# A change to a kernel

A Trainium2 kernel in Tile. Each change is traced through the code before it is run; then its result is given, and at the end why.

## The inputs

From the reference program:

~~~python
kernel_name = 'mk_adj_resnorm_d2_adj_256_42c066'
~~~

The reference program's inputs, by name, type and shape:

~~~text
x: float32 [16, 1024, 256]
adj: float32 [16, 1024, 1024]
L0_gnn_W: float32 [256, 256]
L0_gnn_a1: float32 [256]
L0_gnn_a2: float32 [256]
L0_gnn_g1: float32 [1024]
L0_gnn_b1: float32 [1024]
L0_gnn_g2: float32 [1024]
L0_gnn_b2: float32 [1024]
L0_gnn_g3: float32 [256]
L0_gnn_b3: float32 [256]
L1_gnn_W: float32 [4, 256, 256]
L1_gnn_w1: float32 [4, 256]
L1_gnn_b1: float32 [4]
L1_gnn_w2: float32 [4, 256]
L1_gnn_b2: float32 [4]
L1_gnn_alpha: float32 [4]
L1_gnn_bias: float32 [4, 256]
~~~

## The kernel

This version passes the check below. Parts that the changes do not touch are left out, as marked.

~~~python
from contextlib import ExitStack
import concourse.bass as bass
import concourse.tile as tile
from concourse import mybir
from concourse.masks import make_identity
from concourse._compat import with_exitstack
F32 = mybir.dt.float32
BF16 = mybir.dt.bfloat16
F32R = mybir.dt.float32r
FP16 = mybir.dt.float16
I32 = mybir.dt.int32
U32 = mybir.dt.uint32
AF = mybir.ActivationFunctionType
ALU = mybir.AluOpType
AX = mybir.AxisListType
PSUM = bass.MemoryType.PSUM
P = 128
EPS = 1e-5
SLOPE = 0.2
E1 = 1.718281828459045
# ... lines 21 to 44 left out
):
    nc = tc.nc
    B, N, F = x.shape
    H = W.shape[0]
    K = N // P
    C = F // P
    HALF = 512
    NH = N // HALF
    KH = HALF // P
    cpool = ctx.enter_context(tc.tile_pool(name="cpool", bufs=1))
    dpool = ctx.enter_context(tc.tile_pool(name="dpool", bufs=1, space=bass.MemoryType.DRAM))
    ident = cpool.tile([P, P], F32, name="ident")
# ... lines 57 to 59 left out
    vecs = cpool.tile([P, P], F32, name="vecs")
    s3 = cpool.tile([P, C], F32, name="s3")
    t3 = cpool.tile([P, C], F32, name="t3")
    h_dram = [dpool.tile([P, C, N], F32, name=f"h_dram_{b}") for b in range(B)]
    wh_dram = [dpool.tile([P, K, F], F32, name=f"wh_dram_{b}") for b in range(B)]
# ... lines 65 to 71 stand in the diff
        def __init__(self):
            self.b = 0
            self.mark = cpool.tile([1, 1], F32, name="mark")
# ... lines 75 to 85 left out
    casts = Casts()
    F1, F2 = F + 1, F + 2
# ... lines 88 to 95 stand in the diff
    ones16 = cpool.tile([P, P], BF16, name="ones16")
    nc.vector.memset(ones16, 1.0)
    tri16 = cpool.tile([P, P], BF16, name="tri16")
# ... lines 99 to 109 left out
    with tc.tile_pool(name="ipool", bufs=1) as ipool:
# ... lines 111 to 121 left out
    W1s = cpool.tile([P, C, H, F], F32, name="W1s")
    bias1 = cpool.tile([P, H, F], F32, name="bias1")
    fb_bc = cpool.tile([P, 2 * H], F32, name="fb_bc")
    al_bc = cpool.tile([P, H], F32, name="al_bc")
# ... lines 126 to 132 stand in the diff
    nc.scalar.copy(ones_r, ones)
    def vectors1(wp, wps):
        for fc in range(C):
            nc.sync.dma_start(
                W1s[:, fc], W[:, fc * P : (fc + 1) * P, :].rearrange("h p o -> p h o")
# ... lines 138 to 152 left out
        mc = wp.tile([P, 2 * H], F32, name="mc")
        nc.vector.tensor_scalar(mc, pc, 1.0 / F, None, ALU.mult)
# ... lines 155 to 160 stand in the diff
        nc.sync.dma_start(fb_bc[:, 0:H], lb1.partition_broadcast(P))
        nc.sync.dma_start(fb_bc[:, H : 2 * H], lb2.partition_broadcast(P))
        nc.sync.dma_start(al_bc, alpha.partition_broadcast(P))
        nc.vector.tensor_scalar(om_bc, al_bc, -1.0, 1.0, ALU.mult, ALU.add)
        nc.vector.memset(neg1, -1.0)
    with ExitStack() as l0:
        mpool = l0.enter_context(tc.tile_pool(name="mpool", bufs=2))
        spool = l0.enter_context(tc.tile_pool(name="spool", bufs=1))
        qpool = l0.enter_context(tc.tile_pool(name="qpool", bufs=1))
# ... lines 170 to 177 left out
        F2 = F + 2
        FX = F2 + 2 * H
        with tc.tile_pool(name="apool", bufs=1) as apool, tc.tile_pool(
            name="aps", bufs=2, space=PSUM
        ) as aps, tc.tile_pool(name="aps_w", bufs=4, space=PSUM) as aps_w:
# ... lines 183 to 187 left out
            rows = apool.tile([P, P], F32, name="rows")
# ... lines 189 to 228 left out
            KK = 2
            for b in range(B):
                wx = apool.tile([P, K, FX], F32, tag="wx", name=f"wx_{b}", bufs=3)
                for kk in range(K // KK):
                    px = aps.tile([P, KK, C, P], F32, tag="px", name=f"px0_{b}_{kk}")
# ... lines 234 to 242 left out
                    for k in range(KK):
# ... lines 244 to 247 left out
                                start=(fc == 0), stop=(fc == C - 1),
                            )
# ... lines 250 to 256 stand in the diff
                    load_x(b + 6)
                if b == 1:
# ... lines 259 to 270 left out
        with tc.tile_pool(name="bpool", bufs=1) as bpool, tc.tile_pool(
            name="bps", bufs=2, space=PSUM
        ) as bps, tc.tile_pool(name="bps_t", bufs=2, space=PSUM) as bps_t:
# ... lines 274 to 446 left out
        with tc.tile_pool(name="wk", bufs=1) as wk, tc.tile_pool(
            name="ps_a", bufs=4, space=PSUM
        ) as ps_a, tc.tile_pool(name="ps_s", bufs=2, space=PSUM) as ps_s:
            mn3 = wk.tile([P, B * NH, C], F32, name="mn3")
# ... lines 451 to 470 left out
            def divisors(b):
# ... lines 472 to 479 left out
                rd[b] = wk.tile([P, N], F32, tag="rd", name=f"rd_{b}", bufs=2)
# ... lines 481 to 489 left out
            acc = {}
            def aggregate(b, hf, k):
                for oc in range(C):
                    if k == 0:
                        acc[b, hf, oc] = ps_a.tile([P, HALF], F32, tag="a", name=f"pa_{b}_{hf}_{oc}")
                    nc.tensor.matmul(
                        acc[b, hf, oc],
                        wh[b][:, k, oc * P : (oc + 1) * P],
                        ems[b, k][:, hf * HALF : (hf + 1) * HALF],
                        start=(k == 0),
                        stop=(k == K - 1),
                    )
            def store(b, hf):
# ... lines 503 to 520 stand in the diff
                    nc.sync.dma_start(h_dram[b], hb[b])
            for k in range(K):
# ... lines 523 to 525 left out
            for b in range(B):
                for n in range(NH * K):
# ... lines 528 to 538 left out
                        store(b, 0)
                    if n % 2 == 0 and b + 1 < B:
# ... lines 541 to 546 stand in the diff
                    load(b + 2)
            store(B - 1, NH - 1)
            mv3 = wk.tile([P, C, 2], F32, name="mv3")
            var3 = wk.tile([P, C], F32, name="var3")
            nc.vector.tensor_reduce(mv3[:, :, 0], mn3.rearrange("p n c -> p c n"), AX.X, ALU.add)
# ... lines 552 to 563 left out
    def dense(arm):
        for fc in range(C):
            nc.sync.dma_start(
                W1s[:, fc], W[:, fc * P : (fc + 1) * P, :].rearrange("h p o -> p h o")
            )
        mpool = arm.enter_context(tc.tile_pool(name="mpool", bufs=2))
        xpool = arm.enter_context(tc.tile_pool(name="xpool", bufs=2))
        h2pool = arm.enter_context(tc.tile_pool(name="h2pool", bufs=1))
# ... lines 572 to 580 stand in the diff
        ps_v = arm.enter_context(tc.tile_pool(name="ps_v", bufs=1, space=PSUM))
        ps_f = arm.enter_context(tc.tile_pool(name="ps_f", bufs=1, space=PSUM))
        ps_s = arm.enter_context(tc.tile_pool(name="ps_s", bufs=2, space=PSUM))
        class Graph:
            def __init__(self, b):
                self.b = b
                self.A, self.g, self.w = {}, {}, {}
# ... lines 588 to 598 stand in the diff
                )
                nc.vector.tensor_scalar(
                    hv, hv, s3[:, oc : oc + 1], t31[:, oc : oc + 1], ALU.mult, ALU.add
                )
                nc.vector.scalar_tensor_tensor(hv, m, 1.0, hv, ALU.min, ALU.max)
            def share(self, k):
                if k == 0:
                    self.pf = ps_f.tile([P, K, 2 * H], F32, tag="f", name=f"pf_{self.b}")
# ... lines 607 to 630 left out
            def scale(self, k):
                xk = self.x[:, k, :]
                nc.vector.tensor_scalar(
                    xk, xk, self.rs[:, 1, k : k + 1], self.rs[:, 2, k : k + 1], ALU.mult, ALU.add
                )
# ... lines 636 to 642 stand in the diff
                nc.vector.tensor_tensor(
# ... lines 644 to 646 left out
                f2 = self.f[:, :, H : 2 * H]
# ... lines 648 to 661 left out
            def total(self):
                b = self.b
                t = pk.tile([P, 4, F], F32, tag="hm", name=f"t_{b}", bufs=1)
# ... lines 665 to 667 left out
                px = ps_s.tile([P, F], F32, tag="s", name=f"pX_{b}")
                nc.tensor.matmul(px, ones, t[:, 0], start=True, stop=True)
                self.X = pk.tile([P, F], F32, tag="X", name=f"X_{b}", bufs=2)
# ... lines 671 to 717 left out
                ar = pk.tile([H * K, P], F32, tag="ar", name=f"ar_{self.b}", bufs=2)
# ... lines 719 to 721 left out
                self.A[h] = pk.tile([P, N], F32, tag="A", name=f"A_{self.b}_{h}", bufs=3)
# ... lines 723 to 763 left out
                self.sT = pk.tile([P, C, P], F32, tag="sT", name=f"sT_{self.nm}", bufs=3)
# ... lines 765 to 782 left out
                g.acc[pair] = pk.tile([P, 2, F], F32, tag="acc", name=f"acc_{nm}", bufs=5)
# ... lines 784 to 849 left out
        last, pv, ready = None, None, None
        for u, (g, h, hf) in enumerate(units):
# ... lines 852 to 886 left out
    with ExitStack() as l1:
        xpool = l1.enter_context(tc.tile_pool(name="x1pool", bufs=3))
        hpool = l1.enter_context(tc.tile_pool(name="hpool", bufs=1))
        pk = l1.enter_context(tc.tile_pool(name="pk", bufs=1))
        ps_u = l1.enter_context(tc.tile_pool(name="ps_u", bufs=3, space=PSUM))
        ps_t = l1.enter_context(tc.tile_pool(name="ps_t", bufs=1, space=PSUM))
        ps_v = l1.enter_context(tc.tile_pool(name="ps_v", bufs=2, space=PSUM))
        ps_s = l1.enter_context(tc.tile_pool(name="ps_s", bufs=2, space=PSUM))
        TW = P + 2 * H
        IW = pk.tile([P, C, TW], F32, name="IW")
        for oc in range(C):
            nc.vector.tensor_copy(IW[:, oc, 0:P], ident)
        nc.vector.tensor_copy(IW[:, :, P:TW], WW)
        QR = (H + 1) * QB
# ... lines 901 to 916 left out
        nc.vector.memset(bits[:, QB - 1 : QB], -float(1 << (QB - 1)))
        every = pk.tile([P, 1], I32, name="every")
        nc.vector.memset(every, (1 << QB) - 1)
# ... lines 920 to 935 stand in the diff
        add16 = pk.tile([P, K, NB + 1], BF16, name="add16")
        nc.vector.tensor_copy(add16, add)
        cols = pk.tile([P, K, NQ], FP16, name="cols")
        jj = pk.tile([P, K, NQ], I32, tag="pi", name="jj", bufs=1)
# ... lines 940 to 946 left out
        nc.vector.tensor_reduce(in16, ident.rearrange("p (r q) -> p r q", q=8), AX.X, ALU.add)
        in16h = pk.tile([P, 16], FP16, name="in16h")
# ... lines 949 to 959 stand in the diff
        nc.vector.memset(act, 0.0)
        lanes = pk.tile([P, 16, 8], FP16, name="lanes")
        for i in range(16):
            nc.vector.memset(lanes[:, i], float(i))
        wl = pk.tile([P, H, F], F32, tag="rw", name="wl", bufs=2)
# ... lines 965 to 980 stand in the diff
        class Lists:
            def __init__(self, b):
                self.b, self.rw = b, {}
# ... lines 984 to 990 stand in the diff
                for k in range(K):
                    for q in range(KH):
                        nc.tensor.matmul(
                            self.pc[:, k, q, :], self.rw[hf][:, q, k * P : (k + 1) * P],
                            add16[:, hf * KH + q, :], start=True, stop=True,
# ... lines 996 to 1003 stand in the diff
                    self.wd[:, :, hf * n : (hf + 1) * n].rearrange("p k (q n) -> p k q n", q=KH),
                    self.pc[:, :, :, 0:NB],
                )
                nc.vector.tensor_reduce(self.wl[:, hf], self.pc[:, :, :, NB], AX.X, ALU.add)
# ... lines 1008 to 1023 left out
            def placed(self):
# ... lines 1025 to 1029 left out
                self.hi = pk.tile([P, K, NQ], FP16, tag="hi", name=f"hi_{b}", bufs=1)
                nc.vector.tensor_tensor(self.hi, pp[:, 0:K, :], pi, ALU.subtract)
                nc.vector.tensor_copy(low[:, :, 0:NQ], pi)
            def low(self, part):
# ... lines 1034 to 1037 left out
                    self.B[hf] = pk.tile([P, KH * 6, 16, 8], FP16, tag="rw", name=f"B_{self.b}_{hf}", bufs=2)
                k0 = 2 * (part % 2)
                nc.vector.tensor_tensor(
                    self.B[hf][:, 6 * k0 : 6 * k0 + 12],
                    low[:, 2 * part : 2 * part + 2].rearrange("p k (g q) -> p (k g) q", q=8)
                    .unsqueeze(2).to_broadcast([P, 12, 16, 8]),
                    lanes.unsqueeze(1).to_broadcast([P, 12, 16, 8]), ALU.is_equal,
# ... lines 1045 to 1132 stand in the diff
            for i, (q, level) in enumerate(places):
                OF[q].append((name, i))
        class Chunk:
# ... lines 1136 to 1149 stand in the diff
                    out=self.xc[:, i, :], out_offset=None, in_=xe_dram[g.b % 2],
                    in_offset=bass.IndirectOffsetOnAxis(ap=g.l.ix[:, c : c + 1], axis=0),
                )
            def weigh(self):
                n, xc, g = self.n, self.xc, self.g
                q0, q1 = self.places[0][0], self.places[-1][0]
# ... lines 1156 to 1158 left out
                wi = flat.bitcast(I32)[:, a : a + (n - 1) * step + 1 : step]
                mi = pk.tile([P, n, QB], I32, tag="mi" + self.big, name=f"mi_{self.nm}", bufs=2)
                nc.vector.tensor_tensor(
                    mi, wi.unsqueeze(2).to_broadcast([P, n, QB]),
# ... lines 1163 to 1191 stand in the diff
                )
        class Graph:
            def __init__(self, b):
# ... lines 1195 to 1197 left out
                self.c = {name: Chunk(self, name) for name in CHUNKS}
            def load_h(self):
                b = self.b
                self.h = hpool.tile([P, C, N], F32, tag="h", name=f"h_{b}")
# ... lines 1202 to 1213 stand in the diff
            def exps(self, oc, hf):
                hv = self.h[:, oc, hf * HALF : (hf + 1) * HALF]
                self.m = pk.tile([P, HALF], F32, tag="hm", name=f"hm_{self.b}_{oc}_{hf}", bufs=2)
# ... lines 1217 to 1222 left out
            def elu(self, oc, hf):
                hv = self.h[:, oc, hf * HALF : (hf + 1) * HALF]
# ... lines 1225 to 1232 left out
            def residual(self, k):
                if k == 0:
                    self.fs = pk.tile([P, K, C, 2 * H], F32, tag="fs", name=f"fs_{self.b}", bufs=2)
                    self.mv = pk.tile([P, 2, K], F32, tag="mv", name=f"mv_{self.b}", bufs=2)
                xk = self.x[:, k, 0:F]
                nc.vector.tensor_tensor_reduce(
                    out=xk, in0=self.pz[k][:, :, 0:P], in1=xk.rearrange("p (c f) -> p c f", c=C),
                    scale=1.0, scalar=0.0,
# ... lines 1241 to 1264 left out
            def scale(self, k):
                xk = self.x[:, k, 0:F]
                nc.scalar.activation(
                    xk, xk, AF.Identity, bias=self.rs[:, 2, k : k + 1], scale=self.rs[:, 1, k : k + 1]
                )
# ... lines 1270 to 1276 stand in the diff
                )
                nc.vector.tensor_tensor(
                    self.f, self.f, fb_bc.unsqueeze(1).to_broadcast([P, K, 2 * H]), ALU.add
# ... lines 1280 to 1293 stand in the diff
                k = 4 * part
                nc.vector.tensor_tensor(
                    self.xs[:, 2 * part : 2 * part + 2], self.x[:, k : k + 2], self.x[:, k + 2 : k + 4], ALU.add
                )
            def total(self):
                px = self.px = ps_s.tile([1, F], F32, tag="s", name=f"pX_{self.b}")
# ... lines 1300 to 1318 stand in the diff
                    nc.tensor.matmul(
                        pu[0:QR, 0:F], c.w[:, k].rearrange("p h q -> p (h q)"), c.xc[:, k, 0:F],
                        start=(i == 0), stop=(i == len(OF[q]) - 1),
                    )
            def gather_last(self):
                self.pu = ps_s.tile([P, F], F32, tag="s", name=f"pul_{self.b}")
# ... lines 1325 to 1331 stand in the diff
                self.pt = ps_s.tile([P, C, H, QB], F32, tag="s", name=f"ptl_{self.b}")
                for fc in range(C):
                    nc.tensor.matmul(
                        self.pt[:, fc].rearrange("p h q -> p (h q)"),
# ... lines 1336 to 1338 left out
            def turned_last(self):
                self.sl = pk.tile([P, C, H, QB], F32, tag="sTl", name=f"sTl_{self.b}", bufs=2)
                nc.scalar.copy(self.sl, self.pt)
        HP = 2
        class Unit:
# ... lines 1344 to 1348 left out
            def gather(self, n):
                f, new = self.first, {(0, 0): (0, 1), (0, 1): (2,), (1, 1): (3, 4)}.get((self.hp, n), ())
                if (self.hp, n) == (0, 0):
                    f.pu = {}
                if new:
# ... lines 1354 to 1360 stand in the diff
                if self.hp == 0:
                    f.z = pk.tile([P, NB], F32, tag="z", name=f"z_{self.nm}", bufs=3)
                for i, n in ((0, 2), (2, 1)) if self.hp == 0 else ((3, 2),):
                    nc.vector.reciprocal(f.z[0:QR, i : i + n], f.pu[i, "sums"][0:QR, 0:n])
# ... lines 1365 to 1370 left out
            def turn(self):
                self.pt = ps_t.tile([P, NB, H, QB], F32, tag="t", name=f"pt_{self.nm}")
                for i in range(NB):
                    nc.tensor.matmul(
                        self.pt[:, i].rearrange("p h q -> p (h q)"),
                        self.first.s[0:QR, i, self.hp * P : (self.hp + 1) * P],
                        MX[0:QR].rearrange("p h q -> p (h q)"), start=True, stop=True,
                    )
            def turned(self):
                f, u = self.first, self.it
# ... lines 1381 to 1390 stand in the diff
                    for fc in range(C):
                        nc.tensor.matmul(
                            self.pv[:, hh, :], self.first.sT[:, fc, self.hp * HP + hh, :],
                            W1s[:, fc, self.hp * HP + hh, :],
# ... lines 1395 to 1404 left out
            def sum(self):
                g, it, nm, v = self.g, self.it, self.nm, self.v2
                if self.hp == 0:
                    g.acc = pk.tile([P, HP, F], F32, tag="acc", name=f"acc_{nm}", bufs=2)
# ... lines 1409 to 1414 left out
                self.mv = pk.tile([P, 2], F32, tag="omv", name=f"omv_{nm}", bufs=5)
# ... lines 1416 to 1443 left out
            def close(self):
                if self.hp == 1:
                    nc.scalar.activation(
                        self.o, self.o, AF.Identity, bias=self.rs[:, 2:3], scale=self.rs[:, 1:2]
# ... lines 1448 to 1454 stand in the diff
            'lh': -29, ('rw', 0): -29, ('rw', 1): -28, ('words', 0): -27, ('words', 1):
            -22, 'used': -20, 'places': -20, 'low': (-18, -18, -17, -16), 'high': (-19,
            -15), 'higher': -14, 'pick': -14, 'order': -11, 'lx': -23, 'spans': -12,
            'norm': -11, 'scale': (-11, -11), 'table': -9, 'spread': -10, 'total': -9,
# ... lines 1459 to 1474 stand in the diff
            def each(f, *n):
                return lambda: f(*n)
            def turned(n, f, then, *args):
                first[n] += [each(f, *args)]
# ... lines 1479 to 1510 left out
            for part in range(2):
                early[AT["scale"][part] + 1] += [each(g.halve, part)]
            turned(AT["total"], g.total, g.totalled)
            after[AT["total"] + 1] += [g.store_total]
# ... lines 1515 to 1522 stand in the diff
            return early, first, after, late
        graphs = [Graph(b) for b in range(B)]
# ... lines 1525 to 1603 left out
~~~

## The check

Each version is built for the chip and then run in the instruction-level simulator with its race detector on. The run must end, and the outputs must be finite and agree with the reference within bounds. A version can fail by a data race, a semaphore race, a deadlock, NaN or inf, wrong values, a read of memory that it has not written, or a refusal by the build. The simulator fills memory that was never written with NaN and refuses most reads of bytes that still belong to an earlier tile. Tile gives a tile its slot at its first write; tiles of one tag take their slots in the order in which the code first writes them, while other ready work may be reordered; a deadlock over slots is found when the kernel is built.

## Change 1, to the kernel above

~~~diff
--- before.py
+++ after.py
@@ -65,7 +65,7 @@
     th_dram = dpool.tile([B, N], F32, name="th_dram")
     ec_dram = dpool.tile([B, N], F32, name="ec_dram")
     u_dram = [dpool.tile([N // P, H, 125], F32, name=f"u_dram_{b}") for b in range(B)]
-    v_dram = [dpool.tile([N // P, H, 3], F32, name=f"v_dram_{b}") for b in range(B)]
+    v_dram = [dpool.tile([H, N // P, 3], F32, name=f"v_dram_{b}") for b in range(B)]
     a_dram = [dpool.tile([H, N], F32, name=f"a_dram_{b}") for b in range(B)]
     adj16 = [dpool.tile([N, N], BF16, name=f"adj16_{b}") for b in range(B)]
     class Casts:
@@ -88,8 +88,9 @@
     assert K == 8 and H == 4
     QB, NB = 25, 5
     NQ = K * NB + 1
-    LEVELS = [4] + [2] * 6 + [1] * (NQ - 7)
-    WB = F + 2 * H
+    LEVELS = [1] * (NQ - 1) + [3]
+    LO = 2
+    WB = F1 + 2 * H
     XW = WB + NQ
     FAINT = 1.0e-20
     xe_dram = [dpool.tile([N + 2, XW], F32, name=f"xe_dram_{i}") for i in range(2)]
@@ -126,7 +127,7 @@
     om_bc = cpool.tile([P, H], F32, name="om_bc")
     neg1 = cpool.tile([P, 1], F32, name="neg1")
     WW = cpool.tile([P, C, 2 * H], F32, name="WW")
-    xw = cpool.tile([P, B, K, 2 * H], F32, name="xw")
+    xw_dram = [dpool.tile([N, 2 * H], F32, name=f"xw_dram_{b}") for b in range(B)]
     ones = cpool.tile([P, P], F32, name="ones")
     nc.vector.memset(ones, 1.0)
     ones_r = cpool.tile([P, P], F32R, name="ones_r")
@@ -155,6 +156,9 @@
         nc.vector.tensor_tensor(
             WW, WW, mc.unsqueeze(1).to_broadcast([P, C, 2 * H]), ALU.subtract
         )
+    def shifted1():
+        nc.sync.dma_start(W1s[1:P, 0], W[:, 0 : P - 1, :].rearrange("h p o -> p h o"))
+        nc.sync.dma_start(W1s[:, 1], W[:, P - 1 : F - 1, :].rearrange("h p o -> p h o"))
     def parameters1():
         nc.sync.dma_start(bias1, bias.partition_broadcast(P))
         nc.vector.tensor_scalar(bias1, bias1, 1.0, None, ALU.add)
@@ -250,7 +254,7 @@
                         nc.vector.tensor_copy(wx[:, kk * KK + k, :], pw)
                 nc.sync.dma_start(wh_dram[b], wx[:, :, 0:F])
                 nc.vector.tensor_copy(eT[:, b], wx[:, :, F:F2])
-                nc.gpsimd.tensor_copy(xw[:, b], wx[:, :, F2:FX])
+                nc.sync.dma_start(xw_dram[b].rearrange("(k p) w -> p k w", p=P), wx[:, :, F2:FX])
                 if b % 3 == 1 and b < 12:
                     casts.behind(eT[0:1, b, 0, 0:1])
                 if b + 6 < B:
@@ -503,18 +507,21 @@
                 if hf == 0:
                     hb[b] = wk.tile([P, C, N], F32, tag="hb", name=f"hb_{b}", bufs=2)
                 half = slice(hf * HALF, (hf + 1) * HALF)
+                part = hb[b].rearrange("p c (k q) -> p c k q", k=K)[:, :, :, hf * P // 2 : (hf + 1) * P // 2]
                 n = b * NH + hf
                 sums3 = wk.tile([P, C], F32, tag="sums3", name=f"sums3_{b}_{hf}", bufs=2)
                 for oc in range(C):
                     nc.vector.tensor_tensor_reduce(
-                        out=hb[b][:, oc, half], in0=acc[b, hf, oc], in1=rd[b][:, half], scale=1.0,
+                        out=part[:, oc].rearrange("p k q -> p q k"),
+                        in0=acc[b, hf, oc].rearrange("p (q k) -> p q k", k=K),
+                        in1=rd[b][:, half].rearrange("p (q k) -> p q k", k=K), scale=1.0,
                         scalar=0.0, op0=ALU.mult, op1=ALU.add, accum_out=sums3[:, oc : oc + 1],
                     )
                 nc.vector.tensor_scalar(mn3[:, n, :], sums3, -1.0 / HALF, None, ALU.mult)
                 for oc in range(C):
-                    dist = wk.tile([P, HALF], BF16, tag="dist", name=f"dist_{b}_{hf}_{oc}", bufs=2)
+                    dist = wk.tile([P, K, P // 2], BF16, tag="dist", name=f"dist_{b}_{hf}_{oc}", bufs=2)
                     nc.scalar.activation(
-                        dist, hb[b][:, oc, half], AF.Square, bias=mn3[:, n, oc : oc + 1], scale=1.0,
+                        dist, part[:, oc], AF.Square, bias=mn3[:, n, oc : oc + 1], scale=1.0,
                         accum_out=sq3[:, n, oc : oc + 1],
                     )
                 if hf == NH - 1:
@@ -541,6 +548,8 @@
                         weights(b + 1, n // 2)
                     if n == 2 and b + 2 < B:
                         queries(b + 2)
+                    if n == 3 and b == 4:
+                        shifted1()
                 if b + 1 < B:
                     divisors(b + 1)
                 if b + 2 < B:
@@ -572,9 +581,9 @@
         def load1(b):
             xt = xpool.tile([P, K, F], F32, tag="x", name=f"x2_{b}")
             nc.sync.dma_start(xt, x[b].rearrange("(k p) f -> p k f", p=P))
-            ht = h2pool.tile([P, C, N], F32, tag="h", name=f"h2_{b}")
-            nc.sync.dma_start(ht, h_dram[b])
-            return xt, ht
+            xw = xpool.tile([P, K, 2 * H], F32, tag="xw", name=f"xw2_{b}")
+            nc.sync.dma_start(xw, xw_dram[b].rearrange("(k p) w -> p k w", p=P))
+            return xt, xw
         pk = arm.enter_context(tc.tile_pool(name="pk", bufs=1))
         ps_u = arm.enter_context(tc.tile_pool(name="ps_u", bufs=3, space=PSUM))
         ps_g = arm.enter_context(tc.tile_pool(name="ps_g", bufs=1, space=PSUM))
@@ -588,11 +597,18 @@
                 self.S, self.acc, self.mr = {}, {}, {}
             def load(self):
                 b = self.b
-                self.x, self.h = load1(b)
+                self.x, self.xw = load1(b)
+                self.h = h2pool.tile([P, C, N], F32, tag="hn", name=f"hn2_{b}")
                 self.mt = mask(mpool, b, "mt2")
                 self.mv = pk.tile([P, K, 2], F32, tag="mv", name=f"mv_{b}", bufs=2)
             def elu(self, oc):
                 hv = self.h[:, oc, :]
+                hp = h2pool.tile([P, N], F32, tag="h", name=f"h2_{self.b}_{oc}")
+                nc.sync.dma_start(hp, h_dram[self.b][:, oc])
+                nc.scalar.copy(
+                    hv.rearrange("p (q k) -> p q k", k=K),
+                    hp.rearrange("p (k q) -> p q k", k=K),
+                )
                 m = pk.tile([P, N], F32, tag="hm", name=f"hm_{self.b}_{oc}", bufs=1)
                 nc.scalar.activation(
                     m, hv, AF.Exp, bias=t3[:, oc : oc + 1], scale=s3[:, oc : oc + 1]
@@ -636,7 +652,7 @@
             def factors(self):
                 b = self.b
                 self.f = pk.tile([P, K, 2 * H], F32, tag="f", name=f"f_{b}", bufs=2)
-                nc.vector.tensor_tensor(self.f, self.pf, xw[:, b], ALU.add)
+                nc.vector.tensor_tensor(self.f, self.pf, self.xw, ALU.add)
                 nc.vector.tensor_tensor(
                     self.f, self.f, self.rs[:, 1].unsqueeze(2).to_broadcast([P, K, 2 * H]), ALU.mult
                 )
@@ -920,16 +936,19 @@
         add = pk.tile([P, K, NB + 1], F32, name="add")
         pick = pk.tile([P, NB, QB], F32, name="pick")
         nc.vector.tensor_tensor(
-            pick, ident[:, 0 : NB * QB].rearrange("p (n q) -> p n q", n=NB),
+            pick, ident[:, LO : LO + NB * QB].rearrange("p (q n) -> p n q", n=NB),
             bits.unsqueeze(1).to_broadcast([P, NB, QB]), ALU.mult,
         )
         nc.vector.tensor_reduce(add[:, 0, 0:NB], pick, AX.X, ALU.add)
         nc.vector.tensor_copy(
             add[:, 1:K, 0:NB], add[:, 0, 0:NB].unsqueeze(1).to_broadcast([P, K - 1, NB])
         )
+        rest = pk.tile([P, 3], F32, name="rest")
+        nc.vector.tensor_copy(rest[:, 0:LO], ident[:, 0:LO])
+        nc.vector.tensor_copy(rest[:, LO:3], ident[:, P - 1 : P])
         last = pk.tile([P, K, 3], F32, name="last")
         nc.vector.tensor_tensor(
-            last, ident[:, NB * QB : P].unsqueeze(1).to_broadcast([P, K, 3]),
+            last, rest.unsqueeze(1).to_broadcast([P, K, 3]),
             bits[:, 0 : 3 * K].rearrange("p (k q) -> p k q", q=3), ALU.mult,
         )
         nc.vector.tensor_reduce(add[:, :, NB], last, AX.X, ALU.add)
@@ -949,11 +968,11 @@
         nc.vector.tensor_copy(in16h, in16)
         far = pk.tile([P, 24], FP16, name="far")
         for i in range(24):
-            nc.vector.memset(far[:, i : i + 1], float(2048 + P + 16 * i))
-        rows = pk.tile([P, 9, 8], F32, name="rows")
+            nc.vector.memset(far[:, i : i + 1], float(2048 + 16 * i))
+        rows = pk.tile([P, 8, 8], F32, name="rows")
         nc.vector.memset(rows, float(N))
         nc.vector.memset(rows[0:1, 0:NB, :], float(N + 1))
-        nc.vector.memset(rows[0:1, 6, 0:1], float(N + 1))
+        nc.vector.memset(rows[0:1, NB, 0:1], float(N + 1))
         low = pk.tile([P, K, 48], FP16, name="low")
         nc.vector.memset(low, 99.0)
         act = pk.tile([P, K + 1, NQ], BF16, name="act")
@@ -965,16 +984,12 @@
         nc.sync.dma_start(wl, W[:, F - 1, :].partition_broadcast(P))
         for fc in range(C):
             nc.vector.tensor_tensor(W1s[:, fc], W1s[:, fc], wl, ALU.subtract)
-        nc.sync.dma_start(W1s[P - 1 : P, C - 1], bias1[0:1])
-        FW = 1 + 2 * H
-        fws = [pk.tile([P, K, FW + NQ], F32, name=f"fw_{i}") for i in range(2)]
-        for i in range(2):
-            nc.vector.memset(fws[i][:, :, 0:1], 1.0)
+        nc.sync.dma_start(W1s[0:1, 0], bias1[0:1])
         xr = [pk.tile([1, XW], F32, name=f"xr_{i}") for i in range(2)]
         for i in range(2):
-            nc.vector.memset(xr[i][:, F - 1 : F], float(N) / E1)
-            nc.vector.memset(xr[i][:, F : F + H], 0.0)
-            nc.vector.memset(xr[i][:, F + H : WB], FAINT)
+            nc.vector.memset(xr[i][:, 0:1], float(N) / E1)
+            nc.vector.memset(xr[i][:, F : F1 + H], 0.0)
+            nc.vector.memset(xr[i][:, F1 + H : WB], FAINT)
             nc.vector.tensor_copy(
                 xr[i].bitcast(I32)[:, WB:XW], every[0:1].to_broadcast([1, NQ])
             )
@@ -984,7 +999,7 @@
             def load_rows(self, hf):
                 self.rw[hf] = pk.tile([P, KH, N], BF16, tag="rw", name=f"rw_{self.b}_{hf}", bufs=2)
                 nc.sync.dma_start(
-                    self.rw[hf], adj16[self.b].rearrange("(q p) j -> p q j", p=P)[:, hf * KH : (hf + 1) * KH]
+                    self.rw[hf], adj16[self.b].rearrange("(p q) j -> p q j", q=K)[:, hf * KH : (hf + 1) * KH]
                 )
             def words(self, hf):
                 self.pc = ps_s.tile([P, K, KH, NB + 1], F32, tag="s", name=f"pc_{self.b}_{hf}")
@@ -996,8 +1011,8 @@
                         )
             def worded(self, hf):
                 if hf == 0:
-                    self.fw = fws[self.b % 2]
-                    self.wd = self.fw.bitcast(I32)[:, :, FW : FW + NQ]
+                    self.wt = pk.tile([P, K, NQ], F32, tag="wd", name=f"wd_{self.b}", bufs=2)
+                    self.wd = self.wt.bitcast(I32)
                     self.wl = pk.tile([P, 2, K], F32, tag="wl", name=f"wl_{self.b}", bufs=2)
                 n = KH * NB
                 nc.scalar.copy(
@@ -1045,88 +1060,74 @@
                 )
             def high(self, part):
                 if part == 0:
-                    self.A = pk.tile([P, 8, K, NQ], FP16, tag="hA", name=f"hA_{self.b}", bufs=1)
+                    self.A = pk.tile([P, 8, K, NQ - 1], FP16, tag="hA", name=f"hA_{self.b}", bufs=1)
                 for i in range(4 * part, 4 * part + 4):
                     nc.vector.scalar_tensor_tensor(
-                        self.A[:, i], self.hi, float(2048 + 16 * i), cols, ALU.is_equal, ALU.mult
+                        self.A[:, i], self.hi[:, :, 0 : NQ - 1], float(2048 + 16 * i),
+                        cols[:, :, 0 : NQ - 1], ALU.is_equal, ALU.mult,
                     )
             def higher(self):
-                b = self.b
-                a1 = self.A1 = pk.tile([P, 8, K, 8], FP16, tag="hA1", name=f"hA1_{b}", bufs=1)
-                a2 = self.A2 = pk.tile([P, 16, K], FP16, tag="hA2", name=f"hA2_{b}", bufs=1)
-                for i in range(8):
-                    nc.vector.scalar_tensor_tensor(
-                        a1[:, i], self.hi[:, :, 0:8], float(2048 + P + 16 * i), cols[:, :, 0:8],
-                        ALU.is_equal, ALU.mult,
-                    )
-                nc.vector.tensor_tensor(
-                    a2, self.hi[:, :, 0].unsqueeze(1).to_broadcast([P, 16, K]),
-                    far[:, 8:24].unsqueeze(2).to_broadcast([P, 16, K]), ALU.is_equal,
-                )
-                nc.vector.tensor_tensor(
-                    a2, a2, cols[:, :, 0].unsqueeze(1).to_broadcast([P, 16, K]), ALU.mult
+                q = NQ - 1
+                a2 = self.A2 = pk.tile([P, 24, K], FP16, tag="hA2", name=f"hA2_{self.b}", bufs=1)
+                nc.vector.tensor_tensor(
+                    a2, self.hi[:, :, q].unsqueeze(1).to_broadcast([P, 24, K]),
+                    far.unsqueeze(2).to_broadcast([P, 24, K]), ALU.is_equal,
+                )
+                nc.vector.tensor_tensor(
+                    a2, a2, cols[:, :, q].unsqueeze(1).to_broadcast([P, 24, K]), ALU.mult
                 )
             def pick(self):
-                po = self.po = ps_s.tile([P, 408], F32, tag="s", name=f"po_{self.b}")
-                for g in range(NB + 3):
-                    q0 = (0, 8, 16, 24, 32, 0, 40, 0)[g]
-                    out = po[:, (64 * g if g < 7 else 392) : (64 * (g + 1) if g < 6 else (392 if g == 6 else 408))]
+                po = self.po = ps_s.tile([P, 344], F32, tag="s", name=f"po_{self.b}")
+                for g in range(NB + 1):
                     for k in range(K):
-                        if g < 5:
-                            mv = self.A[:, :, k, q0 : q0 + 8].rearrange("p a q -> p q a")
-                        elif g == 5:
-                            mv = self.A1[:, :, k, :].rearrange("p a q -> p q a")
-                        elif g == 6:
-                            mv = self.A[:, :, k, NQ - 1]
+                        if g < NB:
+                            out = po[:, 64 * g : 64 * (g + 1)]
+                            mv = self.A[:, :, k, 8 * g : 8 * g + 8].rearrange("p a q -> p q a")
                         else:
-                            mv = self.A2[:, :, k]
+                            out, mv = po[:, 320:344], self.A2[:, :, k]
                         nc.tensor.matmul(
-                            out, self.B[k // KH][:, 6 * (k % KH) + q0 // 8].rearrange("p r q -> p (r q)"), mv,
+                            out, self.B[k // KH][:, 6 * (k % KH) + g].rearrange("p r q -> p (r q)"), mv,
                             start=(k == 0), stop=(k == K - 1),
                         )
             def picked(self):
                 b, po = self.b, self.po
-                t = pk.tile([P, 6, 8, 8], F32, tag="hm", name=f"ptt_{b}", bufs=2)
-                V = pk.tile([P, 9, 8], FP16, tag="V", name=f"V_{b}", bufs=1)
-                nc.vector.tensor_tensor(
-                    t, po[:, 0:384].rearrange("p (g q a) -> p g q a", g=6, q=8),
-                    in8.unsqueeze(1).unsqueeze(3).to_broadcast([P, 6, 8, 8]), ALU.mult,
+                t = pk.tile([P, NB, 8, 8], F32, tag="hm", name=f"ptt_{b}", bufs=2)
+                V = pk.tile([P, 8, 8], FP16, tag="V", name=f"V_{b}", bufs=1)
+                nc.vector.tensor_tensor(
+                    t, po[:, 0:320].rearrange("p (g q a) -> p g q a", g=NB, q=8),
+                    in8.unsqueeze(1).unsqueeze(3).to_broadcast([P, NB, 8, 8]), ALU.mult,
                 )
                 with nc.allow_low_precision(reason="one whole number and zeros"):
-                    nc.vector.tensor_reduce(V[:, 0:6], t.rearrange("p g q a -> p g a q"), AX.X, ALU.add)
-                nc.vector.tensor_scalar(V[:, 6], po[:, 384:392], in8[:, 0:1], None, ALU.mult)
+                    nc.vector.tensor_reduce(
+                        V[:, 0:NB], t.rearrange("p g q a -> p g a q"), AX.X, ALU.add
+                    )
                 nc.vector.tensor_scalar(
-                    V[:, 7:9].rearrange("p g a -> p (g a)"), po[:, 392:408], in8[:, 0:1], None, ALU.mult
-                )
-                self.E = pk.tile([P, 9, 8, 16], FP16, tag="E", name=f"E_{b}", bufs=1)
+                    V[:, NB:8].rearrange("p g a -> p (g a)"), po[:, 320:344], in8[:, 0:1], None, ALU.mult
+                )
+                self.E = pk.tile([P, 8, 8, 16], FP16, tag="E", name=f"E_{b}", bufs=1)
                 nc.vector.tensor_tensor(
                     self.E.rearrange("p g a r -> p (g a) r"),
-                    V.rearrange("p g a -> p (g a)").unsqueeze(2).to_broadcast([P, 72, 16]),
-                    in16h.unsqueeze(1).to_broadcast([P, 72, 16]), ALU.mult,
+                    V.rearrange("p g a -> p (g a)").unsqueeze(2).to_broadcast([P, 64, 16]),
+                    in16h.unsqueeze(1).to_broadcast([P, 64, 16]), ALU.mult,
                 )
             def order(self):
-                self.pl = ps_s.tile([P, 9, 8], F32, tag="s", name=f"pl_{self.b}")
-                for g in range(9):
+                self.pl = ps_s.tile([P, 8, 8], F32, tag="s", name=f"pl_{self.b}")
+                for g in range(8):
                     nc.tensor.matmul(
                         self.pl[:, g], self.E[:, g].rearrange("p a r -> p (a r)"), in8h,
                         start=True, stop=True,
                     )
             def indices(self):
-                self.ix = pk.tile([P, 72], U32, tag="ix", name=f"ix_{self.b}", bufs=2)
+                self.ix = pk.tile([P, 64], U32, tag="ix", name=f"ix_{self.b}", bufs=2)
                 nc.vector.tensor_tensor(
                     self.ix, self.pl.rearrange("p g q -> p (g q)"),
                     rows.rearrange("p g q -> p (g q)"), ALU.add,
                 )
         def index(q, level):
-            if level == 0:
-                return q if q < NQ - 1 else 48
-            return 40 + q if level == 1 else 56 + 8 * (level - 2)
-        CHUNKS = {"l": [(NQ - 1, 0)]}
+            return q if q < NQ - 1 else NQ - 1 + 8 * level
+        CHUNKS = {"l": [(NQ - 1, level) for level in range(LEVELS[-1])]}
         for u in range(K):
             CHUNKS[u] = [(NB * u + i, 0) for i in range(NB)]
-        CHUNKS["m"] = [(i, 1) for i in range(NB)]
-        CHUNKS["n"] = [(0, 2), (0, 3)]
-        CHUNKS["o"] = [(NB, 1), (NB + 1, 1)]
         assert sum(len(c) for c in CHUNKS.values()) == sum(LEVELS)
         OF = {q: [] for q in range(NQ)}
         for name, places in CHUNKS.items():
@@ -1136,14 +1137,14 @@
             def __init__(self, g, name):
                 self.g, self.nm, self.places = g, f"{g.b}_{name}", CHUNKS[name]
                 self.n = len(self.places)
-                self.big = "5" if self.n > 2 else "2"
+                self.big = str(self.n)
                 self.u = K if name == "l" else self.places[0][0] // NB
             def fetch(self, i):
                 g = self.g
                 if i == 0:
                     self.xc = pk.tile(
                         [P, self.n, XW], F32, tag="xc" + self.big, name=f"xc_{self.nm}",
-                        bufs=6 if self.n > 2 else 3,
+                        bufs=6 if self.n == NB else 2,
                     )
                 c = index(*self.places[i])
                 nc.gpsimd.indirect_dma_start(
@@ -1163,29 +1164,24 @@
                     ibits.unsqueeze(1).to_broadcast([P, n, QB]), ALU.bitwise_and,
                 )
                 w = self.w = pk.tile(
-                    [P, n, H + 1, QB], F32, tag="w" + self.big, name=f"w_{self.nm}", bufs=4
+                    [P, n, H + 1, QB], F32, tag="w" + self.big, name=f"w_{self.nm}", bufs=4 if n == NB else 2
                 )
                 nc.scalar.copy(w[:, :, H, :], mi)
                 A = g.A[self.u]
                 if self.u == K:
-                    nc.vector.memset(w[:, 0, 0:H, QB - 1 : QB], 0.0)
+                    nc.vector.memset(w[:, :, 0:H, QB - 1 : QB], 0.0)
                     nc.vector.tensor_tensor(
-                        w[:, 0, 0:H, 0 : 3 * K].rearrange("p h (k q) -> p h k q", q=3),
-                        A.rearrange("p k h q -> p h k q"),
-                        xc[:, 0, F : F + H].unsqueeze(2).unsqueeze(3).to_broadcast([P, H, K, 3]),
-                        ALU.mult,
+                        w[:, :, 0:H, 0 : 3 * K], A.unsqueeze(1).to_broadcast([P, n, H, 3 * K]),
+                        xc[:, :, F1 : F1 + H].unsqueeze(3).to_broadcast([P, n, H, 3 * K]), ALU.mult,
                     )
                 else:
-                    i0 = q0 % NB
-                    av = A.rearrange("p h (n q) -> p n h q", n=NB)
-                    av = av[:, i0 : i0 + n] if q0 != q1 else av[:, i0 : i0 + 1].to_broadcast([P, n, H, QB])
                     nc.vector.tensor_tensor(
-                        w[:, :, 0:H, :], av,
-                        xc[:, :, F : F + H].unsqueeze(3).to_broadcast([P, n, H, QB]), ALU.mult,
+                        w[:, :, 0:H, :], A.rearrange("p h (n q) -> p n h q", n=NB),
+                        xc[:, :, F1 : F1 + H].unsqueeze(3).to_broadcast([P, n, H, QB]), ALU.mult,
                     )
                 nc.vector.tensor_tensor(
                     w[:, :, 0:H, :], w[:, :, 0:H, :],
-                    xc[:, :, F + H : WB].unsqueeze(3).to_broadcast([P, n, H, QB]), ALU.max,
+                    xc[:, :, F1 + H : WB].unsqueeze(3).to_broadcast([P, n, H, QB]), ALU.max,
                 )
                 nc.vector.tensor_tensor(
                     w[:, :, 0:H, :], w[:, :, 0:H, :], mi.unsqueeze(2).to_broadcast([P, n, H, QB]), ALU.mult
@@ -1202,12 +1198,18 @@
                 nc.sync.dma_start(self.h, h_dram[b])
             def load_x(self):
                 b = self.b
-                self.x = xpool.tile([P, K, F], F32, tag="x", name=f"x1_{b}")
-                nc.sync.dma_start(self.x, x[b].rearrange("(k p) f -> p k f", p=P))
+                self.xf = xpool.tile([P, K, WB], F32, tag="x", name=f"x1_{b}")
+                self.x = self.xf[:, :, 1:F1]
+                nc.vector.memset(self.xf[:, :, 0:1], 1.0)
+                nc.sync.dma_start(self.x, x[b].rearrange("(p k) f -> p k f", k=K))
+                self.xw = pk.tile([P, K, 2 * H], F32, tag="xw", name=f"xw_{b}", bufs=2)
+                nc.sync.dma_start(self.xw, xw_dram[b].rearrange("(p k) w -> p k w", k=K))
             def rows(self, u):
                 if u == K:
-                    self.A[u] = pk.tile([P, K, H, 3], F32, tag="Al", name=f"A_{self.b}_l", bufs=2)
-                    nc.sync.dma_start(self.A[u], v_dram[self.b].partition_broadcast(P))
+                    self.A[u] = pk.tile([P, H, 3 * K], F32, tag="Al", name=f"A_{self.b}_l", bufs=2)
+                    nc.sync.dma_start(
+                        self.A[u], v_dram[self.b].rearrange("h k q -> h (k q)").partition_broadcast(P)
+                    )
                 else:
                     self.A[u] = pk.tile([P, H, NB * QB], F32, tag="A", name=f"A_{self.b}_{u}", bufs=3)
                     nc.sync.dma_start(self.A[u], u_dram[self.b][u].partition_broadcast(P))
@@ -1270,7 +1272,7 @@
             def factors(self):
                 b = self.b
                 self.f = pk.tile([P, K, 2 * H], F32, tag="f", name=f"f_{b}", bufs=2)
-                nc.vector.tensor_tensor(self.f, self.fs[:, :, 0], xw[:, b], ALU.add)
+                nc.vector.tensor_tensor(self.f, self.fs[:, :, 0], self.xw, ALU.add)
                 nc.vector.tensor_tensor(self.f, self.f, self.fs[:, :, 1], ALU.add)
                 nc.vector.tensor_tensor(
                     self.f, self.f, self.rs[:, 1].unsqueeze(2).to_broadcast([P, K, 2 * H]), ALU.mult
@@ -1280,14 +1282,18 @@
                 )
             def raised(self):
                 b, f2 = self.b, self.f[:, :, H : 2 * H]
-                nc.scalar.activation(self.l.fw[:, :, 1 : 1 + H], f2, AF.Exp)
-                nc.scalar.activation(self.l.fw[:, :, 1 + H : FW], f2, AF.Exp, scale=SLOPE)
+                nc.scalar.activation(self.xf[:, :, F1 : F1 + H], f2, AF.Exp)
+                nc.scalar.activation(self.xf[:, :, F1 + H : WB], f2, AF.Exp, scale=SLOPE)
                 self.e = pk.tile([P, K, H], F32, tag="e", name=f"e_{b}", bufs=2)
                 nc.scalar.activation(self.e, self.f[:, :, 0:H], AF.Exp, scale=1.0 - SLOPE)
+                self.e2 = pk.tile([P, H, K], F32, tag="e2", name=f"e2_{b}", bufs=2)
+                nc.scalar.copy(self.e2, self.e.rearrange("p k h -> p h k"))
             def table(self):
-                rows = xe_dram[self.b % 2][0:N, :].rearrange("(k p) w -> p k w", p=P)
-                nc.sync.dma_start(rows[:, :, 0 : F - 1], self.x[:, :, 0 : F - 1])
-                nc.sync.dma_start(rows[:, :, F - 1 : XW], self.l.fw)
+                rows = xe_dram[self.b % 2][0:N, :]
+                nc.sync.dma_start(
+                    rows.rearrange("(k p) w -> p k w", p=P)[:, :, WB:XW], self.l.wt
+                )
+                nc.sync.dma_start(rows.rearrange("(p k) w -> p k w", k=K)[:, :, 0:WB], self.xf)
             def halve(self, part):
                 if part == 0:
                     self.xs = pk.tile([P, 4, F], F32, tag="xs", name=f"xs_{self.b}", bufs=1)
@@ -1300,19 +1306,26 @@
                 for k in range(4):
                     nc.tensor.matmul(px, ones[:, 0:1], self.xs[:, k], start=(k == 0), stop=(k == 3))
             def totalled(self):
-                nc.scalar.mul(xr[self.b % 2][:, 0 : F - 1], self.px[:, 0 : F - 1], 1.0 / E1)
+                nc.scalar.mul(xr[self.b % 2][:, 1:F], self.px[:, 0 : F - 1], 1.0 / E1)
             def store_total(self):
                 nc.sync.dma_start(xe_dram[self.b % 2][N + 1 : N + 2, :], xr[self.b % 2])
             def spread(self):
-                self.pb = ps_s.tile([K * H, P], F32, tag="s", name=f"pA_{self.b}")
-                nc.tensor.transpose(self.pb, self.e.rearrange("p k h -> p (k h)"), ident)
+                self.pb = ps_s.tile([K * H, 2, P], F32, tag="s", name=f"pA_{self.b}")
+                nc.tensor.transpose(self.pb[:, 0], self.e.rearrange("p k h -> p (k h)"), ident)
+                nc.tensor.transpose(self.pb[:, 1], self.e2.rearrange("p h k -> p (h k)"), ident)
             def spreaded(self):
+                n = NB * QB
                 self.ar = pk.tile([K * H, P], F32, tag="ar", name=f"ar_{self.b}", bufs=2)
-                nc.scalar.copy(self.ar, self.pb)
+                nc.scalar.copy(
+                    self.ar[:, 0:n].rearrange("p (n q) -> p q n", n=NB),
+                    self.pb[:, 0, LO : LO + n].rearrange("p (q n) -> p q n", n=NB),
+                )
+                nc.scalar.copy(self.ar[:, n : n + LO], self.pb[:, 1, 0:LO])
+                nc.scalar.copy(self.ar[:, n + LO : P], self.pb[:, 1, P - 1 : P])
             def store_rows(self):
                 n = NB * QB
                 nc.sync.dma_start(u_dram[self.b].rearrange("k h q -> (k h) q"), self.ar[:, 0:n])
-                nc.sync.dma_start(v_dram[self.b].rearrange("k h q -> (k h) q"), self.ar[:, n:P])
+                nc.sync.dma_start(v_dram[self.b].rearrange("h k q -> (h k) q"), self.ar[:, n:P])
             def gather(self, pu, q):
                 for i, (name, k) in enumerate(OF[q]):
                     c = self.c[name]
@@ -1325,7 +1338,7 @@
                 self.gather(self.pu, NQ - 1)
             def gathered(self):
                 z = pk.tile([P, 1], F32, tag="zl", name=f"zl_{self.b}", bufs=2)
-                nc.vector.reciprocal(z[0:QR], self.pu[0:QR, F - 1 : F])
+                nc.vector.reciprocal(z[0:QR], self.pu[0:QR, 0:1])
                 self.s = pk.tile([P, F], F32, tag="sl", name=f"sl_{self.b}", bufs=1)
                 nc.vector.tensor_scalar(self.s[0:QR], self.pu[0:QR, 0:F], z[0:QR], None, ALU.mult)
             def turn_last(self):
@@ -1354,7 +1367,7 @@
                     pu = ps_u.tile([P, 2, F], F32, tag="u", name=f"pu_{self.nm}_{new[0]}")
                 for i in new:
                     f.pu[i] = pu[:, i - new[0]]
-                    f.pu[i, "sums"] = pu[:, :, F - 1]
+                    f.pu[i, "sums"] = pu[:, :, 0]
                     self.g.gather(f.pu[i], NB * self.it + i)
             def invert(self):
                 f = self.first
@@ -1381,10 +1394,12 @@
                 if self.hp == 0:
                     f.sT = pk.tile([P, C, H, P], F32, tag="sT", name=f"sT_{self.nm}", bufs=2)
                 nc.scalar.copy(
-                    f.sT[:, self.hp, :, 0 : NB * QB].rearrange("p h (n q) -> p n h q", n=NB), self.pt
+                    f.sT[:, self.hp, :, LO : LO + NB * QB].rearrange("p h (q n) -> p n h q", n=NB), self.pt
                 )
                 if self.hp == 1:
-                    nc.scalar.copy(f.sT[:, :, :, NB * QB : P], self.g.sl[:, :, :, 3 * u : 3 * u + 3])
+                    sl = self.g.sl[:, :, :, 3 * u : 3 * u + 3]
+                    nc.scalar.copy(f.sT[:, :, :, 0:LO], sl[:, :, :, 0:LO])
+                    nc.scalar.copy(f.sT[:, :, :, P - 1 : P], sl[:, :, :, LO:3])
             def linear(self):
                 self.pv = ps_v.tile([P, HP, F], F32, tag="v", name=f"pv_{self.nm}")
                 for hh in range(HP):
@@ -1448,7 +1463,7 @@
                     )
             def store(self):
                 if self.hp == 1:
-                    nc.sync.dma_start(out[self.g.b, self.it * P : (self.it + 1) * P, :], self.o)
+                    nc.sync.dma_start(out[self.g.b].rearrange("(p k) f -> p k f", k=K)[:, self.it, :], self.o)
         NU = K * (H // HP)
         EARLY = 30
         AT = {
@@ -1459,16 +1474,10 @@
             'mean': (-17, -14), 'elu': (-26, -25, -24, -23), 'turn': (-22, -21, -19,
             -19, -18, -17, -15, -15), 'gather': -4, 'turn last': 0,
         }
-        FETCH = {
-            'l': (-7,), 0: (-7, -6, -6, -6, -6), 'm': (-6, -6, -5, -5, -4), 'n': (-4,
-            -4), 1: (-4, -3, -3, -3, -3), 'o': (-2, -2), 2: (-1, -1, 0, 0, 0), 3: (1, 1,
-            1, 1, 2), 4: (2, 3, 3, 3, 3), 5: (3, 4, 4, 4, 5), 6: (5, 5, 6, 6, 7), 7: (7,
-            8, 8, 8, 10),
-        }
-        WEIGH = {
-            'l': -5, 0: -3, 'm': -2, 'n': -1, 1: 0, 'o': 0, 2: 2, 3: 4, 4: 6, 5: 8, 6:
-            10, 7: 12,
-        }
+        FETCH = {u: (2 * u - 6,) * 3 + (2 * u - 5,) * 2 for u in range(K)}
+        FETCH['l'] = (-7,) * 3
+        WEIGH = {u: 2 * u - 2 for u in range(1, K)}
+        WEIGH.update({'l': -5, 0: -3})
         def side(g):
             early, first, after, late = ({n: [] for n in range(-EARLY, NU)} for _ in range(4))
             lists = g.l
@@ -1515,8 +1524,7 @@
             for name, c in g.c.items():
                 for i, n in enumerate(FETCH[name]):
                     after[n] += [each(c.fetch, i)]
-                if name in ("l", 0) or isinstance(name, int):
-                    after[WEIGH[name] - 2] += [each(g.rows, c.u)]
+                after[WEIGH[name] - 2] += [each(g.rows, c.u)]
                 late[WEIGH[name]] += [c.weigh]
             turned(AT["gather"], g.gather_last, g.gathered)
             turned(AT["turn last"], g.turn_last, g.turned_last)
~~~

### Trace

1. Hunks in order.
- `v_dram` becomes [H, 8, 3].
- `LEVELS` becomes forty 1s and a 3; `LO` = 2; `WB` = 265; `XW` = 306.
- SBUF `xw` becomes DRAM `xw_dram`, written from `wx`.
- New `shifted1` reloads `W1s`, called at b = 4, n = 3.
- `store` writes `hb` through the permuted view `part`.
- Dense arm: loads `xw`, un-permutes `h` through `hp`.
- `pick`, `rest`, `last`: new column map.
- `far` values change, `rows` reshaped; bias row moves to `W1s[0:1, 0]`; `fws` removed; `xr` columns shift.
- `load_rows` uses "(p q)"; words go to the new tile `wt`, tag "wd".
- `high` to `indices`: groups 9 to 8; `po` 344 columns; chunks m, n, o removed.
- `Chunk`: tags "xc5", "xc3", "w5", "w3"; columns from `F1`.
- `load_x`: `xf` [P, K, WB], rows "(p k)".
- `raised`, `table`, `totalled`, `spread`, `spreaded`, `store_rows`, sums column 0, `turned`, output store.
- `FETCH`, `WEIGH` regenerated.

2. Is the node order consistent? The new order is node = p·8 + k. `part[:, oc]` is [p, k, q] at address k·128 + hf·64 + q. The source column in the half is q·8 + k, so node = (hf·64 + q)·8 + k. Node 9 (hf 0, q 1, k 1) lands at address 129; node 1023 lands at 7·128 + 127 = 1023. Block k of `h` thus holds node p·8 + k at column p, matching `x[b].rearrange("(p k) f -> p k f")`. `xw_dram` is written in natural row order and read "(p k)". The output store writes `[:, self.it, :]` of "(p k)". The dense copy maps address k·128 + q back to q·8 + k. All four agree; the statistics are sums over the same 512 nodes.

3. Is the `W1s` shift right? `xf` column 0 is 1.0 and column c holds feature c − 1. `shifted1` puts W rows 0..126 in partitions 1..127 of chunk 0 and rows 127..254 in chunk 1, so row c is W[c − 1]. Row 0 keeps earlier data through the subtraction of `wl` and is then replaced by `bias1[0:1]`; it was written by `vectors1`, so the read is of written bytes. Feature 255 sits in column 256, outside `c.xc[:, k, 0:F]`, and is carried by the `wl` subtraction. The loop reaches b = 4, since x is [16, 1024, 256] and so B = 16. `dense` reloads the unshifted `W1s` at its top. Whether the dense arm is traced before or after `l1` is in lines left out.

4. Are all columns of `xe_dram` rows written? `table` writes 0:265 from `xf` and 265:306 from `wt`. In `xf`: column 0 by memset, 1:257 by the DMA, 257:261 and 261:265 by `raised`. `xr`: 0 by memset, 1:256 by `totalled`, 256:261 zero, 261:265 `FAINT`, 265:306 `every`. No gap. The two DMAs touch disjoint columns. The words use "(k p)" because `rw[:, q, k * P : (k + 1) * P]` indexes column j naturally, while `xf` uses "(p k)"; both land on row = node. In `wt`, `worded` fills columns 0:20 and 20:40; column 40 is written in lines left out, through `self.wd`, which keeps its name and 41-column shape.

5. Does the bit map agree? `pick` reads ident column 2 + q·5 + n, so partition p = 2 + 5q + n gives bit q of word n; p = 2 is (0, 0), p = 126 is (q 24, n 4). `rest` covers p = 0, 1, 127. `spreaded` writes `ar[n·25 + q]` from `pb[:, 0, 2 + q·5 + n]`, and `weigh` reads "h (n q)". `turned` writes `sT` column 2 + q·5 + n from `pt[n, h, q]`, columns 0:2 and 127 from `sl`. The three extra columns of `ar` come from `pb[:, 1]`, whose rows are (h k), matching `v_dram` "(h k) q" and `A` [H, 24]. Every map closes.

6. PSUM legality. `pb` [32, 2, 128] fp32 is 1024 bytes per partition, one bank; two transposes write disjoint columns without accumulating. `po` is 1376 bytes. Its six groups run one after another, g outer and k inner, each opening with `start=(k == 0)`; the Trainium skill, PSUM — Partial Sum Buffer, states that such a start clears bits and not data, so finished groups survive. `tensor_tensor_reduce` has one PSUM input and 3-dim views, as `residual` does with its operands.

7. Index bookkeeping. `far[i]` = 2048 + 16i, 24 values, covers 384 places, three levels for q = 40. `V[:, 5:8]` takes those 24 columns; `self.B[...][:, 6 * (k % KH) + 5]` is the group holding q = 40, and `in8[:, 0:1]` selects it. `ix` column g·8 + q: q < 40 maps to itself; levels map to 40, 48, 56, all below 64. `rows[0:1, 0:5]` and `rows[0:1, 5, 0:1]` mark the total row once per list, level 0 only. The assert gives 3 + 40 = 43 = 40 + 3.

8. Do the lists still fit? The old `LEVELS` gave word 0 four levels and words 1..6 two, which shows a dense neighbourhood at low node numbers. Now words 0..39 have one level of 128 places. Word (k, n) holds nodes (2 + 5q + n)·8 + k, so nodes 16 and up with stride 40, and nodes 0..15 all fall in word 40, which gets three levels: (p = 0, 1) × 8 k. The heavy low nodes go to the wide list and the rest are spread. The overflow test and the adjacency data are left out.

9. Slots. "xc3" and "w3" have one tile per graph with bufs=2. "xc5" with bufs=6: chunk u is fetched at 2u − 6, 2u − 5, weighed at 2u − 2, and gathered near unit 2u; chunk u + 6 first writes at 2u + 6, after release. Chunk 0 of the next graph fetches at 16 − 6 = 10, the same cadence as chunk 8. "w5" bufs=4 covers an 8-step span. `xf` (bufs=3) is loaded at −23 and read by `table` and `halve` near −9; with its last read assumed to fall before 16: 39 steps, under 48. `xw` lives −23 to about −11; `wt` from −26 to −9, 17 steps, two slots of period 16. Dense `hp` has one slot, released by its copy before the next `elu`. `g.rows` at `WEIGH` − 2 precedes each `weigh`. No cycle appears.

10. Space. Gains per partition in `l1`: `xf` 3 × 288, `wt` 2 × 1312, "xc3" 2 × 3672 against 3 × 2440; losses: `xw` in `cpool`, `fws` 3200, `hA1`. Dense gains 4 KiB for `hp`. The totals cannot be formed from the printed pools.

11. Weighing. No printed line gives a fault. The riskiest new access is the gather from `xe_dram` rows assembled by two DMAs with different row maps; it is closed by `[:, :, WB:XW]` under "(k p)" and `[:, :, 0:WB]` under "(p k)" covering all 306 columns. Residual risks are list overflow with one level, dense-arm space, and unseen uses of moved columns. The forecast is a pass.

Verdict before the run: it passes the check (chance of passing: 66 in 100).

### Result

The version passed the check. It also gave the right result on a Trainium2 chip.

## Why change 1 passed

A near version read memory that it had not written, or went out of bounds:

~~~text
RuntimeError: Attempt to read data for sbuf tensor xr_0_5390 (id: 820) accessed memory that's potentially conflicting with
  - wh_14_4887 (line 270, id: 728)
~~~

From that version to this one:

~~~diff
--- before.py
+++ after.py
@@ -989,5 +989,5 @@
         for i in range(2):
             nc.vector.memset(xr[i][:, 0:1], float(N) / E1)
-            nc.vector.memset(xr[i][:, F1 : F1 + H], 0.0)
+            nc.vector.memset(xr[i][:, F : F1 + H], 0.0)
             nc.vector.memset(xr[i][:, F1 + H : WB], FAINT)
             nc.vector.tensor_copy(
~~~

The easiest place to break was the one-partition tile `xr`, which `store_total` sends whole: `nc.sync.dma_start(xe_dram[self.b % 2][N + 1 : N + 2, :], xr[self.b % 2])`, all 306 columns.

The change moved the constant to column 0 and the totals to `[:, 1:F]`, columns 1 to 255. The weight columns now start at `F1` = 257. Column 256 is feature 255's place in `xf`, and `totalled` never fills it. Only `nc.vector.memset(xr[i][:, F : F1 + H], 0.0)`, columns 256 to 260, writes it. `FAINT` covers 261 to 264 and `every` covers 265 to 305.

The near version began that memset at `F1`, so it covered only 257 to 260 and left column 256 unwritten. The message names a read of `xr_0_5390` conflicting with `wh_14_4887`, an earlier tile whose bytes were still there. The reader is not named; it is likely a DMA of the whole `xr` row.

The rule comes from the check and the message: every byte that a DMA like this one reads must have been written under the tile's own name. The column ranges come from the code. On a chip the stale word would likely be harmless, since the printed compute reads of a gathered row take `0:F` and columns from `F1` up (not run).

The trace in hindsight. Step 4 decided it, listing every writer of `xr` and finding "256:261 zero" with no gap; step 11 named full-row coverage as the main risk, but for the two DMAs of `table`, not for `xr`.

Step 9 has a false remark: "weighed at 2u − 2" does not hold for chunk 0, which `WEIGH.update({'l': -5, 0: -3})` weighs at −3; the slot count does not depend on it. Its "39 steps, under 48" for `xf` rested on an assumed last read in left-out lines.

Steps 3 (arm order), 4 (`wt` column 40), 7 and 8 rested on left-out lines. The pass settles slot cycles and space. It does not by itself show that the lists fit, since the overflow test and the call of `dense` are left out.

To carry over. When a change shifts columns in a row tile that a DMA stores whole, list each writer's range in numbers and confirm that they cover every column, including one that no later compute uses.
